# A change to a kernel

A Trainium2 kernel in raw Bass. Each change is traced through the code before it is run; then its result is given, and at the end why.

## The inputs

From the reference program:

~~~python
kernel_name = 'mk_decoder_preln_d1_seqx_r2_84d666'
~~~

The reference program's inputs, by name, type and shape:

~~~text
x: float32 [16, 100, 512]
ctx_1024: float32 [16, 722, 512]
L0_attn_WQ: float32 [512, 2048]
L0_attn_bQ: float32 [2048]
L0_attn_WK: float32 [512, 512]
L0_attn_bK: float32 [512]
L0_attn_WV: float32 [512, 2048]
L0_attn_bV: float32 [2048]
L0_attn_WO: float32 [512, 512]
L0_attn_bO: float32 [512]
L0_attn_sink_scalars: float32 [64]
L0_attn_v_nulls: float32 [64, 32]
L0_xattn_Wq: float32 [512, 512]
L0_xattn_bq: float32 [512]
L0_xattn_Wk: float32 [512, 512]
L0_xattn_bk: float32 [512]
L0_xattn_Wv: float32 [512, 512]
L0_xattn_bv: float32 [512]
L0_xattn_Wo: float32 [512, 512]
L0_xattn_bo: float32 [512]
L0_ffn_w_freq_real: float32 [512, 512]
L0_ffn_w_freq_imag: float32 [512, 512]
L0_ffn_bias: float32 [512]
~~~

## The kernel

This version passes the check below. Parts that the changes do not touch are left out, as marked.

~~~python
from contextlib import ExitStack
import numpy as np
import concourse.bass as bass
import concourse.mybir as mybir
F32 = mybir.dt.float32
F32R = mybir.dt.float32r
ALU = mybir.AluOpType
ACT = mybir.ActivationFunctionType
AX = mybir.AxisListType
B, T, D, KV = 16, 100, 512, 722
DH, NH, NBR = 32, 16, 4
CC = D // 128
BRANCHES = [(16, 0), (128, 16), (128, 0), (256, 144)]
LIVE = [br for br, (high, low) in enumerate(BRANCHES) if low < T]
NL = len(LIVE)
assert LIVE == list(range(NL)) and NL == NBR - 1
TOPK = 32
SCALE = DH ** -0.5
LN_EPS = 1e-5
RMS_EPS = float(np.finfo(np.float32).eps)
REMOVED = -3.0e38
# ... lines 22 to 24 left out
    def next(self, n=1):
        return At(self.const + n, self.reg, self.factor)
    def count(self, per, k):
        n = self.const * per + k
        return n if self.reg is None else self.reg * (self.factor * per) + n
def need(eng, sem, value):
    if not isinstance(value, int) or value > 0:
        eng.wait_ge(sem, value)
def settle(eng):
    eng.nop(nofuse=True)
class Order:
    def __init__(self, eng, sem):
        self.eng, self.sem, self.n = eng, sem, 0
    def mark(self, ins):
        ins.then_inc(self.sem, 1)
        self.n += 1
        return self.n
    def after(self, n):
        self.eng.wait_ge(self.sem, n)
# ... lines 44 to 56 left out
def spectral_program(nc, A, M):
    FOLDS = ("pp", "mp", "pm", "mm")
    even, pairs, odd = slice(0, D // 2 + 1), slice(1, D // 2), slice(D // 2 + 1, D)
    with ExitStack() as ctx:
        sb = lambda n, s, d=F32: ctx.enter_context(nc.sbuf_tensor("sp_" + n, s, d))
        sem = lambda n: ctx.enter_context(nc.semaphore("sp_" + n))
        W = {n: sb("W" + n, [128, CC, D]) for n in FOLDS}
        Y = W["pp"]
        G, X = sb("G", [128, CC, D]), sb("X", [128, CC, D])
# ... lines 66 to 121 left out
def self_program(nc, A, x1_dram):
    NQ = NL * D
    NQK = NQ + D
    QB = NQK // D
    HEADS = NQK // DH
    QC = NQK // 128
    HK = 4
    PV = HK * NL * (DH + 1)
    RING = NH * NL * T // D
    SV = 2
    with ExitStack() as ctx:
        sb = lambda n, s, d=F32: ctx.enter_context(nc.sbuf_tensor("sa_" + n, s, d))
        ps = lambda n, s: ctx.enter_context(nc.psum_tensor("sa_" + n, s, F32))
        sem = lambda n: ctx.enter_context(nc.semaphore("sa_" + n))
# ... lines 136 to 139 left out
        ident = sb("ident", [128, 128])
        cos, sin = sb("cos", [T, DH // 2]), sb("sin", [T, DH // 2])
        bias_qk, bias_o = sb("bias_qk", [T, NQK]), sb("bias_o", [T, D])
        bv3, vn3, es3, k3, r3, cb = (sb(n, [128, CC]) for n in ("bv3", "vn3", "es3", "k3", "r3", "cb"))
        bvl = sb("bvl", [128, NL, CC])
        xin, xn, xres, x1 = (sb(n, [T, D]) for n in ("xin", "xn", "xres", "x1"))
        stats, mv, rstd = sb("stats", [T, 6]), sb("mv", [T, 2]), sb("rstd", [T, 1])
        xT = sb("xT", [128, CC, T])
# ... lines 148 to 150 left out
        minus_half, step = sb("minus_half", [T, HEADS]), sb("step", [1, 1])
        tmp = sb("tmp", [T, NQ])
        qkTh, qkTl = sb("qkTh", [128, QC, T], F32R), sb("qkTl", [128, QC, T], F32R)
        E = sb("E", [128, NH, NL, T])
        V = sb("V", [T + 1, NH, NL, DH + 1])
        rden = sb("rden", [T, NH * NL])
        ctxr, ctxT = sb("ctxr", [T, D]), sb("ctxT", [128, CC, T])
# ... lines 158 to 172 left out
        s_mm, e_ready, masked = sem("s_mm"), sem("e_ready"), sem("masked")
        pv_mm, pv_used, ctx_ready = sem("pv_mm"), sem("pv_used"), sem("ctx_ready")
        cT_mm, cT_ready, y_mm, x1_ready = sem("cT_mm"), sem("cT_ready"), sem("y_mm"), sem("x1_ready")
# ... lines 176 to 228 left out
        def _(pool):
# ... lines 230 to 237 left out
            order = Order(pool, pool_order)
# ... lines 239 to 241 left out
            def body(b, cur, prev, nxt):
# ... lines 243 to 249 left out
                for g in range(QB + 1):
                    if cur and g < NH // 4:
                        pool.wait_ge(e_ready, b.count(NH, 4 * g + 4))
                        order.mark(pool.tensor_tensor(step[:, :], minus_half[0:1, 0:1], minus_half[0:1, 0:1], ALU.mult))
                        for br in LIVE:
# ... lines 255 to 257 left out
                            for base, sign in windows:
                                order.after(order.n)
                                ins = pool.affine_select(
# ... lines 261 to 273 left out
        def _(act):
# ... lines 275 to 319 left out
        def _(dve):
# ... lines 321 to 324 left out
            order = Order(dve, dve_order)
# ... lines 326 to 350 left out
            def body(b, cur, prev, nxt):
# ... lines 352 to 375 left out
                if nxt:
# ... lines 377 to 380 left out
                    for n in range(QB + 1):
                        if n < QB:
                            dve.wait_ge(qk_mm, bn.count(QB, n + 1))
                            dve.tensor_tensor(qk[:, D * n:D * n + D], pp[0:T, qk_bank(n), :],
                                              bias_qk[:, D * n:D * n + D], ALU.add).then_inc(qk_ready, 1)
                        if n:
                            part = ss[:, NH * (n - 1):NH * n]
                            dve.wait_ge(sq_ready, bn.count(QB, n))
                            ins = dve.tensor_reduce(part, rq3[:, NH * (n - 1):NH * n, :], AX.X, ALU.add)
                            if n <= NL:
                                then(ins)
                                ins = dve.tensor_scalar(part, part, 1.0 / DH, RMS_EPS, ALU.mult, ALU.add)
                            ins.then_inc(ss_ready, 1)
                    need(dve, v3_mm, b.count(1, 1))
                    dve.tensor_reduce(xsum[:, :], xT[:, :, :], AX.X, ALU.add).then_inc(sum_ready, 1)
# ... lines 396 to 402 left out
                    dve.tensor_tensor(second, second, t3, ALU.add).then_inc(roped, 1)
                if cur:
# ... lines 405 to 407 left out
                    dve.tensor_tensor(out3[:, :], out3[:, :], cb[:, :], ALU.add).then_inc(out3_ready, 1)
# ... lines 409 to 416 left out
                    for k in range(4):
                        ins = dve.tensor_tensor(t4[:, k], pv[:, k, :, 0:DH],
                                                rden[:, n4 * k:n4 * k + n4].unsqueeze(2).broadcast_to((T, n4, DH)), ALU.mult)
                        ins.then_inc(pv_used, 1)
# ... lines 421 to 424 left out
                    dve.tensor_tensor(c3, c3, t5[:, 2], ALU.add).then_inc(ctx_ready, 1)
# ... lines 426 to 428 left out
        def _(pe):
            pe.wait_ge(lo_made, CC * QB)
            def body(b, cur, prev, nxt):
# ... lines 432 to 464 left out
                if prev:
# ... lines 466 to 468 left out
                    last.then_inc(y_mm, 1)
# ... lines 470 to 477 left out
                for n in range(QB):
                    if cur:
                        for h in range(4 * n, 4 * n + 4):
                            if h < 4:
                                need(pe, pv_used, b.count(4, 0))
                            else:
                                pe.wait_ge(e_ready, b.count(NH, h - 3))
# ... lines 485 to 487 left out
                            split3(pe, heads(pq[0:T, h % 4, 0:NL * T], NL), k(qkTh), k(qkTl), q(qkTh), q(qkTl),
                                   True, True).then_inc(s_mm, 1)
                    if nxt:
# ... lines 491 to 496 left out
                        cols = slice(D * n, D * n + D)
# ... lines 498 to 509 left out
                if cur:
# ... lines 511 to 514 left out
                    for h in range(NH):
                        for br in range(NL):
                            at = ((h % HK) * NL + br) * (DH + 1)
# ... lines 518 to 521 left out
class Tile:
    REST = 4 * T - 3 * 128
    def __init__(self, i):
        self.i = i
        self.rest = i == 12
        self.g, self.t = divmod(i, 3)
        self.rows = 4 * self.REST if self.rest else 128
        self.dims = 128 if self.rest else 2 * DH
    def blocks(self):
        if self.rest:
            return [(DH * g, slice(self.REST * g, self.REST * (g + 1)), 3 * DH, g, slice(T - self.REST, T))
                    for g in range(4)]
        out = []
        for n in range(2):
            h = self.t + n
            lo, hi = max(128 * self.t, T * h), min(128 * self.t + 128, T * h + T)
            out.append((DH * n, slice(lo - 128 * self.t, hi - 128 * self.t), DH * h, self.g, slice(lo - T * h, hi - T * h)))
        return out
def cross_program(nc, A, M, x1_dram, out_dram):
    NT = 13
    STEPS = [[Tile(i) for i in range(NT)][2 * s:2 * s + 2] for s in range(7)]
    TILES = [t for s in STEPS for t in s]
    KC = 6
    HALF = 3 * 128
    HALVES = [(0, HALF), (HALF, KV - HALF)]
    KEY0 = [128 * k for k in range(KC - 1)] + [KV - 128]
    SPLIT = 150
    RING = 4
# ... lines 550 to 554 left out
    with ExitStack() as ctx:
        sb = lambda n, s, d=F32: ctx.enter_context(nc.sbuf_tensor("ca_" + n, s, d))
        ps = lambda n, s: ctx.enter_context(nc.psum_tensor("ca_" + n, s, F32))
        sem = lambda n: ctx.enter_context(nc.semaphore("ca_" + n))
        chunks = lambda t, n: t.rearrange("p (c d) -> p c d", c=n)
        WkH, WkL, WvH, WvL = (sb(n, [128, CC, D], F32R) for n in ("WkH", "WkL", "WvH", "WvL"))
        WqT, WoT = sb("WqT", [128, CC, D]), sb("WoT", [128, CC, D])
        ident = sb("ident", [128, 128])
# ... lines 563 to 569 stand in the diff
        KH = [sb(f"KH{p}", [128, CC, KV], F32R) for p in range(2)]
        KL = [sb(f"KL{p}", [128, CC, KV], F32R) for p in range(2)]
        V = [sb(f"V{p}", [128, KC, D]) for p in range(2)]
        QH, QL = sb("QH", [128, CC, 4 * T], F32R), sb("QL", [128, CC, 4 * T], F32R)
# ... lines 574 to 585 stand in the diff
        stats, mv, rstd = sb("stats", [T, 6]), sb("mv", [T, 2]), sb("rstd", [T, 1])
        xT = sb("xT", [128, CC, T])
# ... lines 588 to 593 stand in the diff
        ctx_in, x_in, x2_free = sem("ctx_in"), sem("x_in"), sem("x2_free")
        ctx_hi, ctx_lo = sem("ctx_hi"), sem("ctx_lo")
        kv_mm, kv_out, k_hi, k_lo = sem("kv_mm"), sem("kv_out"), sem("k_hi"), sem("k_lo")
        var1_ready, rstd1_ready, xn1_ready, x1T_mm, x1T_ready = (
            sem(n) for n in ("var1_ready", "rstd1_ready", "xn1_ready", "x1T_mm", "x1T_ready"))
        var2_ready, rstd2_ready, xn2_ready, x2T_mm, x2T_ready = (
            sem(n) for n in ("var2_ready", "rstd2_ready", "xn2_ready", "x2T_mm", "x2T_ready"))
# ... lines 601 to 609 stand in the diff
                 (ident[:, :], A["ident"]), (tail_keys[:, :], A["tail_keys"]),
                 (bq[:, :], A["xbq"]), (bk[:, :], A["xbk"]), (bv[:, :], A["xbv"]),
                 (bias_o[:, :], A["xbo"][0:1, :].broadcast_to((T, D))),
                 (bias_f[:, :], A["ffn_bias"][0:1, :].broadcast_to((T, D)))]
        WSPLIT = [(A["WkT"], WkH, WkL, c) for c in range(CC)] + [(A["WvT"], WvH, WvL, c) for c in range(CC)]
        def ring(t, b_par):
            return (t.i + 2 * b_par) % RING
        def before(b, t, n):
            if t.i >= n:
                return b, t.i - n
            return b.next(-1), ({0: 10, 1: 11, 2: 12, 3: 9}[t.i] if n == 4 else NT - n + t.i)
# ... lines 621 to 631 left out
        def tiles_at(s, b, par, tiles, prev, nxt):
            nb, np_ = b.next(1), 1 - par
            pb = b.next(-1)
            cur = [(b, par, t) for t in STEPS[s]] if tiles else []
            if s:
                last = [(b, par, t) for t in STEPS[s - 1]] if tiles else []
            else:
                last = [(pb, 1 - par, t) for t in STEPS[6]] if prev else []
            if s < 6:
                coming = [(b, par, t) for t in STEPS[s + 1]] if tiles else []
# ... lines 642 to 651 stand in the diff
            return [(b.next(), 1 - par, n) for n in PLAN[s][part]] if nxt else []
        block = ctx.enter_context(nc.Block())
        @block.sync
        def _(sp):
# ... lines 656 to 662 stand in the diff
                for piece in range(2):
                    need(sp, ctx_hi, b.next().count(4, 2 * half + piece))
                    need(sp, ctx_lo, b.next().count(4, 2 * half + piece))
                    src = A["ctxT"][bass.ds(i, 1), 256 * piece:256 * piece + 256, k0:k0 + kn]
                    sp.dma_start(raw[:, :, 0:kn], src.rearrange("o (c p) k -> p (o c) k", p=128)).then_inc(ctx_in, 16)
            def body(b, par, tiles, prev, nxt):
                if nxt:
# ... lines 670 to 672 left out
                    sp.dma_start(xin[:, :], batch_of(x1_dram, b, 1)).then_inc(x_in, 16)
                    load_context(b, 1)
                if prev:
                    sp.wait_ge(out_ready, b.count(1, 0))
                    sp.dma_start(batch_of(out_dram, b, -1), x2[:, :]).then_inc(x2_free, 16)
            sp.sem_inc(x2_free, 16)
            each_batch(sp, body)
            sp.wait_ge(x2_free, 16 * B + 16)
        @block.gpsimd
        def _(pool):
            for t in (QH[:, :, :], QL[:, :, :], RH[:, :], RL[:, :]):
# ... lines 684 to 689 stand in the diff
                k0, kn = HALVES[half]
                i = 4 * half + g
                pool.wait_ge(k_hi, bn.count(8, i + 1))
                pool.tensor_tensor(KL[pn][:, g, k0:k0 + kn], K32[:, 0:kn],
                                   KH[pn][:, g, k0:k0 + kn].bitcast(F32), ALU.subtract).then_inc(k_lo, 1)
            def context_low(bn, piece):
                kn, cs = HALVES[piece // 2][1], slice(2 * (piece % 2), 2 * (piece % 2) + 2)
                if piece % 2 == 0:
                    need(pool, kv_mm, bn.count(NSL, 7 * (piece // 2)))
# ... lines 699 to 735 stand in the diff
            pe.wait_ge(bias_ready, 1)
            pe.wait_ge(w_lo, len(WSPLIT))
            def project(bn, pn, n):
                half, kind, k = SLICES[n]
                k0, kn = HALVES[half]
                if n % 7 == 0:
                    pe.wait_ge(ctx_lo, bn.count(4, 2 * half + 2))
                need(pe, kv_out, bn.count(NSL, n - 1))
                for c in range(CC):
                    if kind == "K":
                        cols = slice(128 * k, 128 * k + 128)
                        last = split3(pe, pF[:, n % 2, 0:kn], WkH[:, c, cols], WkL[:, c, cols],
                                      cH[:, c, 0:kn], cL[:, c, 0:kn], c == 0, c == CC - 1)
                    else:
                        keys = slice(KEY0[k] - k0, KEY0[k] - k0 + 128)
                        last = split3(pe, pF[:, n % 2, :], cH[:, c, keys], cL[:, c, keys],
                                      WvH[:, c, :], WvL[:, c, :], c == 0, c == CC - 1)
                last.then_inc(kv_mm, 1)
            def transposed(x, done):
                for c in range(CC):
# ... lines 756 to 763 stand in the diff
                parts = [(slice(0, 512 - SPLIT), slice(SPLIT, 512)), (slice(512 - SPLIT, KV), slice(512, KV + SPLIT))]
                for keys, cols in parts:
                    out = pS[0:t.rows, cols]
                    if t.rest:
                        for g in range(4):
                            rows = slice(t.rows * g, t.rows * g + t.rows)
                            last = split3(pe, out, RH[:, rows], RL[:, rows], KH[tp][:, g, keys], KL[tp][:, g, keys],
                                          g == 0, g == 3)
                    else:
                        rows = slice(128 * t.t, 128 * t.t + 128)
                        last = split3(pe, out, QH[:, t.g, rows], QL[:, t.g, rows],
                                      KH[tp][:, t.g, keys], KL[tp][:, t.g, keys], True, True)
                last.then_inc(s_mm, 1)
            def weights_T(tb, tp, t):
                pe.wait_ge(p_ready, tb.count(NT, t.i + 1))
                need(pe, pt_ready, tb.count(NT, t.i))
# ... lines 780 to 814 stand in the diff
                    if s == 3 and prev:
                        pe.wait_ge(xn2_ready, b.count(1, 0))
                        transposed(xn, x2T_mm)
                    if s == 4 and prev:
                        pe.wait_ge(x2T_ready, b.count(1, 0))
# ... lines 820 to 853 stand in the diff
                            for c in range(CC):
# ... lines 855 to 872 stand in the diff
                    need(act, kv_mm, bn.count(NSL, 7 * (piece // 2)))
                act.wait_ge(ctx_in, bn.count(64, 16 * (piece + 1)))
                act.activation(cH[:, cs, 0:kn], raw[:, :, 0:kn], ACT.Copy).then_inc(ctx_hi, 1)
            def keep(bn, pn, n):
                half, kind, k = SLICES[n]
                act.wait_ge(kv_mm, bn.count(NSL, n + 1))
                if kind == "V":
                    scale = tail_keys[:, 0:1] if k == KC - 1 else 1.0
                    act.activation(V[pn][:, k, :], pF[:, n % 2, :], ACT.Copy, scale=scale).then_inc(kv_out, 1)
                    return
                k0, kn = HALVES[half]
                i = 4 * half + k
                need(act, k_lo, bn.count(8, i))
                act.activation(K32[:, 0:kn], pF[:, n % 2, 0:kn], ACT.Identity,
                               bias=bk[:, k:k + 1]).then_inc(kv_out, 1)
                act.wait_ge(kv_out, bn.count(NSL, n + 1))
# ... lines 889 to 997 stand in the diff
            dve.tensor_tensor(bias_o[:, :], pX[0:T, :], bias_o[:, :], ALU.add).then_inc(bias_ready, 1)
            def body(b, par, tiles, prev, nxt):
                bn, pb = b.next(), b.next(-1)
                for s in range(7):
                    cur, last, coming = tiles_at(s, b, par, tiles, prev, nxt)
                    n_of = {}
                    for tb, tp, t in cur:
                        r, rows = ring(t, tp), slice(0, t.rows)
                        ob, oi = before(tb, t, RING)
# ... lines 1007 to 1063 stand in the diff
                            dve.wait_ge(x2_free, b.count(16, 0))
                            dve.tensor_tensor(x2[:, :], pX[0:T, :], xb[1 - par][:, :], ALU.add).then_inc(x2_ready, 1)
                            dve.wait_ge(x2_ready, b.count(1, 0))
                            settle(dve)
                        if k == 2 and s == 2 and prev:
                            need(dve, x1T_mm, b.count(1, 1) if nxt or tiles else b.count(1, 0))
# ... lines 1070 to 1076 stand in the diff
                                              ALU.subtract, ALU.mult).then_inc(xn1_ready, 1)
                order.finish()
            each_batch(dve, body)
def program(nc, A, out):
# ... lines 1081 to 1085 left out
def kernel(**inputs):
# ... lines 1087 to 1090 left out
    cols = lambda v: np.ascontiguousarray(v.reshape(-1, 128).T)
# ... lines 1092 to 1103 left out
    same = sine[:, None] == sine[None, :]
# ... lines 1105 to 1127 left out
    A = {k: nc.dram_tensor("in_" + k, v.shape, F32, kind="ExternalInput").ap() for k, v in arrays.items()}
# ... lines 1129 to 1132 left out
~~~

## The check

Each version is built for the chip and then run in the instruction-level simulator with its race detector on. The run must end, and the outputs must be finite and agree with the reference within bounds. A version can fail by a data race, a semaphore race, a deadlock, NaN or inf, wrong values, a read of memory that it has not written, or a refusal by the build. The simulator fills memory that was never written with NaN and refuses most reads of bytes that still belong to an earlier tile. The race detector takes semaphore waits and drains, with what follows from them, as order. Queue order serves between TensorE's matmuls and transposes, except in the row-tile case below; on another engine it does not order a compute instruction's write after an earlier compute instruction's read, whatever the distance. It also counts as data races, when nothing orders them, two engines on one PSUM bank and 32-partition quadrant, reads included; two matmuls from different row tiles of one tiling mode into one bank and quadrant; and two Pool instructions in which different Q7 cores both read or both write the same 16 partitions, the cores being counted from each operand's start partition. A wait on an engine's compute instruction covers its earlier compute instructions. Most reads of SBUF or PSUM bytes last written under another tensor's name are refused, padding included.

## Change 1, to the kernel above

~~~diff
--- before.py
+++ after.py
@@ -563,7 +563,7 @@
         tail_keys = sb("tail_keys", [128, 1])
         bq, bk, bv = (sb(n, [128, CC]) for n in ("bq", "bk", "bv"))
         bias_o, bias_f = sb("bias_o", [T, D]), sb("bias_f", [T, D])
-        minus_half = sb("minus_half", [T, 1])
+        minus_half, minus_one = sb("minus_half", [T, 1]), sb("minus_one", [128, 1])
         raw = sb("raw", [128, 2, HALF])
         cH, cL = sb("cH", [128, CC, HALF], F32R), sb("cL", [128, CC, HALF], F32R)
         K32 = sb("K32", [128, HALF])
@@ -574,12 +574,11 @@
         REST = Tile.REST
         RH, RL = (sb(n, [128, 5 * 4 * REST], F32R) for n in ("RH", "RL"))
         S = [sb(f"S{r}", [128, KV]) for r in range(RING)]
-        E = [sb(f"E{r}", [128, KV]) for r in range(RING)]
-        W = [sb(f"W{r}", [128, KV]) for r in range(2)]
+        W = [sb(f"W{r}", [128, KV]) for r in range(RING)]
         top = [sb(f"top{r}", [128, TOPK]) for r in range(RING)]
         shift, Z, rZ = (sb(n, [128, RING]) for n in ("shift", "Z", "rZ"))
         PT = sb("PT", [128, KC, 128])
-        On = sb("On", [128, 128])
+        NR = sb("NR", [128, 2, T])
         ctxT = sb("ctxT", [128, CC, T])
         xin, xn, x2 = (sb(n, [T, D]) for n in ("xin", "xn", "x2"))
         xb = [sb(f"xb{p}", [T, D]) for p in range(2)]
@@ -588,6 +587,9 @@
         pS, pT = ps("pS", [128, 1024]), ps("pT", [128, 1024])
         pO, pF, pX = ps("pO", [128, 512]), ps("pF", [128, 2, 512]), ps("pX", [128, 512])
         scores = pS[:, SPLIT:SPLIT + KV]
+        NUM, DEN = 0, 2 * T
+        GROUPS = 5
+        PARTS = 2 * (NT - 1) + 1
         setup_in, w_in, w_hi, w_lo = sem("setup_in"), sem("w_in"), sem("w_hi"), sem("w_lo")
         zeroed, bias_mm, bias_ready = sem("zeroed"), sem("bias_mm"), sem("bias_ready")
         dve_order, pool_order, act_order = sem("dve_order"), sem("pool_order"), sem("act_order")
@@ -601,9 +603,10 @@
         xb_ready = sem("xb_ready")
         q_mm, q_ready, q_hi, q_lo = sem("q_mm"), sem("q_ready"), sem("q_hi"), sem("q_lo")
         s_mm, s_ready, shift_ready, e_ready = sem("s_mm"), sem("s_ready"), sem("shift_ready"), sem("e_ready")
+        peaked, removed = sem("peaked"), sem("removed")
         picked, f_ready, z_ready, rz_ready, p_ready = (sem(n) for n in ("picked", "f_ready", "z_ready", "rz_ready", "p_ready"))
-        pt_mm, pt_ready, o_mm, o_ready, ot_mm, ot_ready = (
-            sem(n) for n in ("pt_mm", "pt_ready", "o_mm", "o_ready", "ot_mm", "ot_ready"))
+        pt_mm, pt_ready, o_mm, o_kept, ot_ready = (
+            sem(n) for n in ("pt_mm", "pt_ready", "o_mm", "o_kept", "ot_ready"))
         y_mm, x2_ready, x2f_ready, f_mm, out_ready = (sem(n) for n in ("y_mm", "x2_ready", "x2f_ready", "f_mm", "out_ready"))
         SETUP = [(WqT[:, :, :], A["WqT"].rearrange("(c p) o -> p c o", p=128)),
                  (WoT[:, :, :], A["WoT"].rearrange("(c p) o -> p c o", p=128)),
@@ -642,10 +645,12 @@
             else:
                 coming = [(nb, np_, t) for t in STEPS[0]] if nxt else []
             return cur, last, coming
-        def late_tile(s, b, par, tiles, prev):
-            if s == 0:
-                return [(b.next(-1), 1 - par, STEPS[5][1])] if prev else []
-            return [(b, par, STEPS[s - 2][1])] if s > 1 and tiles else []
+        def parts_done(b, t, before=False):
+            return b.count(PARTS, 2 * t.i if before else min(2 * t.i + 2, PARTS))
+        def group_of(t):
+            if t.rest:
+                return GROUPS - 1
+            return t.g if t.t == 2 else None
         def slices(s, part, b, par, tiles, nxt):
             if s == 0:
                 return [(b, par, n) for n in PLAN[s][part]] if tiles else []
@@ -656,7 +661,7 @@
             for t, a in SETUP:
                 sp.dma_start(t, a).then_inc(setup_in, 16)
             for u, (w, _, _, c) in enumerate(WSPLIT):
-                sp.dma_start(E[u % 4][:, 0:D] if u < 4 else S[u % 4][:, 0:D], w[128 * c:128 * c + 128, :]).then_inc(w_in, 16)
+                sp.dma_start(W[u % 4][:, 0:D] if u < 4 else S[u % 4][:, 0:D], w[128 * c:128 * c + 128, :]).then_inc(w_in, 16)
             def load_context(b, half):
                 k0, kn = HALVES[half]
                 i = b.const + 1 if b.reg is None else b.reg * b.factor + (b.const + 1)
@@ -684,6 +689,7 @@
                 pool.memset(t.bitcast(F32), 0.0).then_inc(zeroed, 1)
             order = Order(pool, pool_order)
             order.mark(pool.memset(minus_half[:, :], -0.5))
+            order.mark(pool.memset(minus_one[:, :], -1.0))
             order.finish()
             def key_low(bn, pn, n):
                 half, _, g = SLICES[n]
@@ -699,37 +705,79 @@
                 pool.wait_ge(ctx_hi, bn.count(4, piece + 1))
                 pool.tensor_tensor(cL[:, cs, 0:kn], raw[:, :, 0:kn], cH[:, cs, 0:kn].bitcast(F32),
                                    ALU.subtract).then_inc(ctx_lo, 1)
+            def shifts(tb, tp, t):
+                r, rows = ring(t, tp), slice(0, t.rows)
+                pool.wait_ge(peaked, tb.count(NT, t.i + 1))
+                settle(pool)
+                pool.tensor_scalar(shift[rows, r:r + 1], top[r][rows, 0:1], -SCALE, None,
+                                   ALU.mult).then_inc(shift_ready, 1)
+            def weights(tb, tp, t):
+                r, rows = ring(t, tp), slice(0, t.rows)
+                ob, oi = before(tb, t, RING)
+                pool.wait_ge(e_ready, tb.count(NT, t.i + 1))
+                pool.wait_ge(f_ready, tb.count(NT, t.i + 1))
+                pool.tensor_tensor(S[r][rows, :], S[r][rows, :], W[r][rows, :], ALU.subtract).then_inc(p_ready, 1)
+                need(pool, o_mm, parts_done(ob, Tile(oi)))
+                pool.wait_ge(z_ready, tb.count(NT, t.i + 1))
+                pool.tensor_tensor(rZ[rows, r:r + 1], Z[rows, r:r + 1], minus_one[rows, :], ALU.pow).then_inc(rz_ready, 1)
+            def place_output(tb, tp, t):
+                n = group_of(t)
+                if n is None or t.rest:
+                    return
+                if n == 0:
+                    need(pool, y_mm, tb.count(1, 0))
+                pool.wait_ge(o_kept, tb.count(GROUPS, n + 1))
+                pool.tensor_tensor(ctxT[:, n, :], NR[:, 0, :], NR[:, 1, :], ALU.mult).then_inc(ot_ready, 1)
+            def query_low(bn):
+                pool.drain()
+                for h in range(4):
+                    rows, cols = slice(DH * h, DH * h + DH), slice(T * h, T * h + T)
+                    pool.wait_ge(q_hi, bn.count(5, h + 1))
+                    need(pool, q_lo, bn.count(5, h))
+                    pool.tensor_tensor(QL[rows, :, cols], xT[rows, :, :], QH[rows, :, cols].bitcast(F32),
+                                       ALU.subtract).then_inc(q_lo, 1)
+                pool.wait_ge(q_hi, bn.count(5, 5))
+                pool.wait_ge(q_lo, bn.count(5, 4))
+                pool.tensor_tensor(chunks(RL[3 * DH:128, :], 4)[:, :, 0:REST], xT[3 * DH:128, :, T - REST:T],
+                                   chunks(RH[3 * DH:128, :], 4)[:, :, 0:REST].bitcast(F32),
+                                   ALU.subtract).then_inc(q_lo, 1)
+                pool.wait_ge(q_lo, bn.count(5, 5))
             def body(b, par, tiles, prev, nxt):
                 bn, pn = b.next(), 1 - par
                 for s in range(7):
                     cur, last, coming = tiles_at(s, b, par, tiles, prev, nxt)
-                    for tb, tp, t in last:
-                        r = ring(t, tp)
-                        pool.wait_ge(f_ready, tb.count(NT, t.i + 1))
-                        pool.tensor_tensor(E[r][0:t.rows, :], E[r][0:t.rows, :], S[r][0:t.rows, :],
-                                           ALU.subtract).then_inc(p_ready, 1)
+                    for x in cur:
+                        shifts(*x)
+                    for x in last:
+                        weights(*x)
                     if s == 2 and prev:
                         pool.wait_ge(var2_ready, b.count(1, 0))
                         pool.tensor_tensor(rstd[:, :], mv[:, 1:2], minus_half[:, :], ALU.pow).then_inc(rstd2_ready, 1)
-                    if s == 3 and prev:
-                        pool.wait_ge(xn2_ready, b.count(1, 0))
-                        pool.tensor_tensor(x2[:, :], x2[:, :], bias_f[:, :], ALU.add).then_inc(x2f_ready, 1)
-                    if s == 4 and nxt:
+                    if s == 3 and nxt:
                         pool.wait_ge(var1_ready, bn.count(1, 1))
                         pool.tensor_tensor(rstd[:, :], mv[:, 1:2], minus_half[:, :], ALU.pow).then_inc(rstd1_ready, 1)
-                        pool.wait_ge(bias_ready, 1)
-                        pool.tensor_tensor(xb[pn][:, :], xin[:, :], bias_o[:, :], ALU.add).then_inc(xb_ready, 1)
                     if s in (0, 1, 3, 4) and nxt:
                         context_low(bn, 2 * (s // 3) + s % 3)
                     for x in slices(s, 0, b, par, tiles, nxt) + slices(s, 1, b, par, tiles, nxt):
                         if SLICES[x[2]][1] == "K":
                             key_low(*x)
+                    for x in last:
+                        place_output(*x)
+                    if s == 3 and prev:
+                        pool.wait_ge(xn2_ready, b.count(1, 0))
+                        pool.tensor_tensor(x2[:, :], x2[:, :], bias_f[:, :], ALU.add).then_inc(x2f_ready, 1)
+                    if s == 4 and nxt:
+                        pool.wait_ge(bias_ready, 1)
+                        pool.wait_ge(xn1_ready, bn.count(1, 1))
+                        pool.tensor_tensor(xb[pn][:, :], xin[:, :], bias_o[:, :], ALU.add).then_inc(xb_ready, 1)
+                    if s == 5 and nxt:
+                        query_low(bn)
                 order.finish()
             each_batch(pool, body)
         @block.tensor
         def _(pe):
             pe.wait_ge(setup_in, 16 * len(SETUP))
-            pe.wait_ge(zeroed, 5)
+            pe.wait_ge(zeroed, 6)
             for c in range(CC):
                 last = pe.matmul(pX[0:T, :], xT[:, c, :], WoT[:, c, :], start=c == 0, stop=c == CC - 1)
             last.then_inc(bias_mm, 1)
@@ -756,8 +804,8 @@
                     last = pe.transpose(pX[:, T * c:T * c + T], x[:, 128 * c:128 * c + 128], ident[0:T, 0:T])
                 last.then_inc(done, 1)
             def score(tb, tp, t):
-                if t.i == 0:
-                    pe.wait_ge(q_lo, tb.count(5, 5))
+                if t.i == 0 or t.rest:
+                    pe.wait_ge(q_lo, tb.count(5, 5 if t.rest else 4))
                 if t.t == 0 or t.rest:
                     pe.wait_ge(k_lo, tb.count(8, 5 + min(t.g, 3)))
                 need(pe, s_ready, tb.count(NT, t.i))
@@ -780,35 +828,53 @@
                 settle(pe)
                 for k in range(KC):
                     last = pe.transpose(pT[:, 128 * k:128 * k + t.rows],
-                                        E[ring(t, tp)][0:t.rows, KEY0[k]:KEY0[k] + 128], ident[0:t.rows, 0:t.rows])
+                                        S[ring(t, tp)][0:t.rows, KEY0[k]:KEY0[k] + 128], ident[0:t.rows, 0:t.rows])
                 last.then_inc(pt_mm, 1)
             def values(tb, tp, t):
+                r = ring(t, tp)
                 pe.wait_ge(pt_ready, tb.count(NT, t.i + 1))
-                need(pe, ot_ready, tb.count(NT, t.i))
+                pe.wait_ge(rz_ready, tb.count(NT, t.i + 1))
                 if t.i == 0:
                     pe.wait_ge(kv_out, tb.count(NSL, NSL))
+                if t.rest:
+                    pe.wait_ge(o_kept, tb.count(GROUPS, 3))
+                elif t.t == 0:
+                    need(pe, o_kept, tb.count(GROUPS, max(t.g - 1, 0)))
+                settle(pe)
+                if t.rest:
+                    n = t.rows
+                    pe.matmul(pO[3 * DH:128, DEN:DEN + n], rZ[0:n, r:r + 1].broadcast_to((n, DH)), ident[0:n, 0:n],
+                              start=True, stop=True)
+                    for g in range(4):
+                        at = NUM + REST * g
+                        for k in range(KC):
+                            last = pe.matmul(pO[3 * DH:128, at:at + REST], V[tp][:, k, 128 * g + 3 * DH:128 * g + 128],
+                                             PT[:, k, REST * g:REST * g + REST], start=k == 0, stop=k == KC - 1)
+                    last.then_inc(o_mm, 1)
+                    return
+                at = T * (t.g % 2)
+                for _, cols, to, g, q in t.blocks():
+                    pe.matmul(pO[to:to + DH, DEN + at + q.start:DEN + at + q.stop],
+                              rZ[:, r:r + 1].broadcast_to((128, DH)), ident[:, cols], start=True, stop=True)
                 for k in range(KC):
-                    if t.rest:
-                        rhs = V[tp][:, k, :].rearrange("p (g h d) -> p g h d", g=4, h=4)[:, :, 3, :]
-                    else:
-                        h = 4 * t.g + t.t
-                        rhs = V[tp][:, k, DH * h:DH * h + t.dims]
-                    out = pO[0:t.rows, 0:t.dims]
-                    if t.rest:
-                        out = out.rearrange("p (g d) -> p g d", g=4)
-                    last = pe.matmul(out, PT[:, k, 0:t.rows], rhs, start=k == 0, stop=k == KC - 1)
-                last.then_inc(o_mm, 1)
-            def output_T(tb, tp, t):
-                pe.wait_ge(o_ready, tb.count(NT, t.i + 1))
-                settle(pe)
-                pe.transpose(pO[0:t.dims, 256:256 + t.rows], On[0:t.rows, 0:t.dims],
-                             ident[0:t.rows, 0:t.rows]).then_inc(ot_mm, 1)
+                    for _, cols, to, g, q in t.blocks():
+                        last = pe.matmul(pO[to:to + DH, NUM + at + q.start:NUM + at + q.stop],
+                                         V[tp][:, k, 128 * g + to:128 * g + to + DH], PT[:, k, cols],
+                                         start=k == 0, stop=k == KC - 1)
+                        if k == KC - 1:
+                            last.then_inc(o_mm, 1)
             def body(b, par, tiles, prev, nxt):
                 bn = b.next()
                 for s in range(7):
                     cur, last, coming = tiles_at(s, b, par, tiles, prev, nxt)
+                    if coming:
+                        score(*coming[0])
+                    for x in slices(s, 0, b, par, tiles, nxt):
+                        project(*x)
+                    if last:
+                        weights_T(*last[0])
                     if s == 1 and prev:
-                        pe.wait_ge(ot_ready, b.count(NT, 0))
+                        pe.wait_ge(ot_ready, b.count(GROUPS, 0))
                         for c in range(CC):
                             ins = pe.matmul(pX[0:T, :], ctxT[:, c, :], WoT[:, c, :], start=c == 0, stop=c == CC - 1)
                         ins.then_inc(y_mm, 1)
@@ -820,34 +886,18 @@
                         for c in range(CC):
                             ins = pe.matmul(pX[0:T, :], xT[:, c, :], M[:, c, :], start=c == 0, stop=c == CC - 1)
                         ins.then_inc(f_mm, 1)
-                    if coming and s < 6:
-                        score(*coming[0])
-                    for x in late_tile(s, b, par, tiles, prev):
-                        values(*x)
-                    for x in slices(s, 0, b, par, tiles, nxt):
+                    for x in slices(s, 1, b, par, tiles, nxt):
                         project(*x)
                     if last:
-                        weights_T(*last[0])
-                    for x in late_tile(s, b, par, tiles, prev):
-                        output_T(*x)
-                    if s < 6 and len(coming) > 1:
+                        values(*last[0])
+                    if len(coming) > 1:
                         score(*coming[1])
                     if s == 5 and nxt:
                         need(pe, out_ready, b.count(1, 0))
                         pe.wait_ge(xn1_ready, bn.count(1, 1))
                         transposed(xn, x1T_mm)
-                    if last:
-                        values(*last[0])
-                    if s == 6 and coming:
-                        score(*coming[0])
                     if len(last) > 1:
                         weights_T(*last[1])
-                    if s == 6 and coming:
-                        score(*coming[1])
-                    if s == 5 and last:
-                        output_T(*last[0])
-                    for x in slices(s, 1, b, par, tiles, nxt):
-                        project(*x)
                     if s == 5 and nxt:
                         pe.wait_ge(x1T_ready, bn.count(1, 1))
                         for o in range(CC):
@@ -855,18 +905,18 @@
                                 ins = pe.matmul(pX[:, T * o:T * o + T], WqT[:, c, 128 * o:128 * o + 128], xT[:, c, :],
                                                 start=c == 0, stop=c == CC - 1)
                         ins.then_inc(q_mm, 1)
-                    if s != 5 and last:
-                        output_T(*last[0])
+                    if len(last) > 1:
+                        values(*last[1])
             each_batch(pe, body)
         @block.scalar
         def _(act):
             for u, (_, wh, _, c) in enumerate(WSPLIT):
-                src = E[u % 4] if u < 4 else S[u % 4]
+                src = W[u % 4] if u < 4 else S[u % 4]
                 act.wait_ge(w_in, 16 * len(WSPLIT))
                 act.activation(wh[:, c, :], src[:, 0:D], ACT.Copy).then_inc(w_hi, 1)
             act.wait_ge(setup_in, 16 * len(SETUP))
             act.wait_ge(w_lo, len(WSPLIT))
-            act.wait_ge(zeroed, 5)
+            act.wait_ge(zeroed, 6)
             def context_high(bn, piece):
                 kn, cs = HALVES[piece // 2][1], slice(2 * (piece % 2), 2 * (piece % 2) + 2)
                 if piece % 2 == 0:
@@ -889,109 +939,96 @@
                 act.activation(KH[pn][:, k, k0:k0 + kn], K32[:, 0:kn], ACT.Copy).then_inc(k_hi, 1)
             def exps_left(tb, tp, t):
                 r, rows = ring(t, tp), slice(0, t.rows)
+                ob, oi = before(tb, t, RING)
                 act.wait_ge(picked, tb.count(NT, t.i + 1))
-                act.wait_ge(e_ready, tb.count(NT, t.i + 1))
-                act.activation(S[r][rows, :], W[(t.i + tp) % 2][rows, :], ACT.Exp, bias=shift[rows, r:r + 1],
+                act.wait_ge(shift_ready, tb.count(NT, t.i + 1))
+                act.activation(W[r][rows, :], W[r][rows, :], ACT.Exp, bias=shift[rows, r:r + 1],
                                scale=SCALE).then_inc(f_ready, 1)
+                need(act, rz_ready, ob.count(NT, oi + 1))
                 act.activation(top[r][rows, :], top[r][rows, :], ACT.Exp, bias=shift[rows, r:r + 1],
                                scale=SCALE, accum_out=Z[rows, r:r + 1]).then_inc(z_ready, 1)
             def exps(tb, tp, t):
                 r, rows = ring(t, tp), slice(0, t.rows)
-                ob, oi = before(tb, t, RING)
-                need(act, pt_mm, ob.count(NT, oi + 1))
+                act.wait_ge(removed, tb.count(NT, t.i + 1))
                 act.wait_ge(shift_ready, tb.count(NT, t.i + 1))
-                act.activation(E[r][rows, :], S[r][rows, :], ACT.Exp, bias=shift[rows, r:r + 1],
+                act.activation(S[r][rows, :], S[r][rows, :], ACT.Exp, bias=shift[rows, r:r + 1],
                                scale=SCALE).then_inc(e_ready, 1)
             def keep_scores(tb, tp, t):
                 ob, oi = before(tb, t, RING)
-                need(act, p_ready, ob.count(NT, oi + 1))
+                need(act, pt_mm, ob.count(NT, oi + 1))
                 act.wait_ge(s_mm, tb.count(NT, t.i + 1))
                 act.activation(S[ring(t, tp)][0:t.rows, :], scores[0:t.rows, :], ACT.Copy).then_inc(s_ready, 1)
             def keep_weights_T(tb, tp, t):
-                need(act, o_mm, tb.count(NT, t.i))
+                need(act, o_mm, parts_done(tb, t, before=True))
                 act.wait_ge(pt_mm, tb.count(NT, t.i + 1))
                 act.activation(PT[:, :, 0:t.rows], chunks(pT[:, 0:KC * 128], KC)[:, :, 0:t.rows],
                                ACT.Copy).then_inc(pt_ready, 1)
-            def normalise(tb, tp, t):
-                r = ring(t, tp)
-                act.wait_ge(rz_ready, tb.count(NT, t.i + 1))
-                act.wait_ge(o_mm, tb.count(NT, t.i + 1))
-                need(act, ot_mm, tb.count(NT, t.i))
-                act.activation(On[0:t.rows, 0:t.dims], pO[0:t.rows, 0:t.dims], ACT.Copy,
-                               scale=rZ[0:t.rows, r:r + 1]).then_inc(o_ready, 1)
-            def place_output(tb, tp, t):
-                if t.i == 0:
-                    need(act, y_mm, tb.count(1, 0))
-                act.wait_ge(ot_mm, tb.count(NT, t.i + 1))
-                for p, cols, to, g, q in t.blocks():
-                    ins = act.activation(ctxT[to:to + DH, g, q], pO[p:p + DH, 256 + cols.start:256 + cols.stop], ACT.Copy)
-                ins.then_inc(ot_ready, 1)
+            def keep_output(tb, tp, t):
+                n = group_of(t)
+                if n is None:
+                    return
+                need(act, ot_ready, tb.count(GROUPS, n))
+                act.wait_ge(o_mm, parts_done(tb, t))
+                src = pO[:, 0:4 * T].rearrange("p (a g q) -> p a g q", a=2, g=2)[:, :, n % 2, :]
+                out = NR[:, :, :]
+                if t.rest:
+                    src, out = (x[3 * DH:128, :, 0:4 * REST] for x in (src, out))
+                act.activation(out, src, ACT.Copy).then_inc(o_kept, 1)
             def body(b, par, tiles, prev, nxt):
                 bn, pn = b.next(), 1 - par
                 for s in range(7):
                     cur, last, coming = tiles_at(s, b, par, tiles, prev, nxt)
                     for x in last:
                         exps_left(*x)
-                    if s == 6 and nxt:
+                    for x in cur:
+                        exps(*x)
+                    if s in (1, 4) and nxt:
+                        context_high(bn, 2 * (s // 3) + 1)
+                    for x in slices(s, 0, b, par, tiles, nxt):
+                        keep(*x)
+                    if last:
+                        keep_weights_T(*last[0])
+                    if coming:
+                        keep_scores(*coming[0])
+                    if s == 3 and prev:
+                        act.wait_ge(x2T_mm, b.count(1, 0))
+                        act.activation(xT[:, :, :], chunks(pX[:, 0:CC * T], CC), ACT.Copy).then_inc(x2T_ready, 1)
+                    for x in slices(s, 1, b, par, tiles, nxt):
+                        keep(*x)
+                    if s == 5 and nxt:
+                        act.wait_ge(x1T_mm, bn.count(1, 1))
+                        act.activation(xT[:, :, :], chunks(pX[:, 0:CC * T], CC), ACT.Copy).then_inc(x1T_ready, 1)
+                    if last:
+                        keep_output(*last[0])
+                    if len(last) > 1:
+                        keep_weights_T(*last[1])
+                    if len(coming) > 1:
+                        keep_scores(*coming[1])
+                    if s == 5 and nxt:
                         act.wait_ge(q_mm, bn.count(1, 1))
                         for c in range(CC):
                             act.activation(xT[:, c, :], pX[:, T * c:T * c + T], ACT.Identity,
                                            bias=bq[:, c:c + 1]).then_inc(q_ready, 1)
-                        need(act, s_mm, b.count(NT, NT))
+                        need(act, s_mm, b.count(NT, NT if tiles else 0))
                         act.wait_ge(q_ready, bn.count(CC, CC))
                         for h in range(4):
                             rows = slice(DH * h, DH * h + DH)
                             act.activation(QH[rows, :, T * h:T * h + T], xT[rows, :, :], ACT.Copy).then_inc(q_hi, 1)
                         act.activation(chunks(RH[3 * DH:128, :], 4)[:, :, 0:REST], xT[3 * DH:128, :, T - REST:T],
                                        ACT.Copy).then_inc(q_hi, 1)
-                    for x in cur:
-                        exps(*x)
-                    if s == 3 and prev:
-                        act.wait_ge(x2T_mm, b.count(1, 0))
-                        act.activation(xT[:, :, :], chunks(pX[:, 0:CC * T], CC), ACT.Copy).then_inc(x2T_ready, 1)
-                    if s in (1, 4) and nxt:
-                        context_high(bn, 2 * (s // 3) + 1)
-                    if coming and s < 6:
-                        keep_scores(*coming[0])
-                    for x in late_tile(s, b, par, tiles, prev):
-                        normalise(*x)
-                    for x in slices(s, 0, b, par, tiles, nxt):
-                        keep(*x)
-                    if last:
-                        keep_weights_T(*last[0])
-                    for x in late_tile(s, b, par, tiles, prev):
-                        place_output(*x)
-                    if s == 0 and nxt:
-                        context_high(bn, 0)
-                    if s < 6 and len(coming) > 1:
-                        keep_scores(*coming[1])
-                    if s == 5 and nxt:
-                        act.wait_ge(x1T_mm, bn.count(1, 1))
-                        act.activation(xT[:, :, :], chunks(pX[:, 0:CC * T], CC), ACT.Copy).then_inc(x1T_ready, 1)
-                    if last:
-                        normalise(*last[0])
-                    if s == 6 and coming:
-                        keep_scores(*coming[0])
                     if len(last) > 1:
-                        keep_weights_T(*last[1])
-                    if s == 6 and coming:
-                        keep_scores(*coming[1])
-                    if s == 5 and last:
-                        place_output(*last[0])
-                    for x in slices(s, 1, b, par, tiles, nxt):
-                        keep(*x)
-                    if s != 5 and last:
-                        place_output(*last[0])
-                    if s == 3 and nxt:
-                        context_high(bn, 2)
+                        keep_output(*last[1])
+                    if s in (0, 3) and nxt:
+                        context_high(bn, 2 * (s // 3))
             each_batch(act, body)
         @block.vector
         def _(dve):
             order = Order(dve, dve_order)
+            dve.memset(pO[:, :], 0.0).then_inc(zeroed, 1)
             dve.wait_ge(setup_in, 16 * len(SETUP))
             dve.tensor_copy(xT[:, :, :], bv[:, :].unsqueeze(2).broadcast_to((128, CC, T))).then_inc(zeroed, 1)
             for u, (_, wh, wl, c) in enumerate(WSPLIT):
-                src = E[u % 4] if u < 4 else S[u % 4]
+                src = W[u % 4] if u < 4 else S[u % 4]
                 dve.wait_ge(w_hi, u + 1)
                 dve.tensor_tensor(wl[:, c, :], src[:, 0:D], wh[:, c, :].bitcast(F32), ALU.subtract).then_inc(w_lo, 1)
             dve.wait_ge(bias_mm, 1)
@@ -1007,57 +1044,49 @@
                         need(dve, z_ready, ob.count(NT, oi + 1))
                         dve.wait_ge(s_ready, tb.count(NT, t.i + 1))
                         settle(dve)
-                        order.after(max(order.n - 2, 0))
-                        n_of[t.i] = order.mark(dve.max(top[r][rows, 0:8], S[r][rows, :]))
-                    for tb, tp, t in cur:
-                        r, rows = ring(t, tp), slice(0, t.rows)
-                        order.after(n_of[t.i])
-                        dve.tensor_scalar(shift[rows, r:r + 1], top[r][rows, 0:1], -SCALE, None,
-                                          ALU.mult).then_inc(shift_ready, 1)
+                        dve.max(top[r][rows, 0:8], S[r][rows, :]).then_inc(peaked, 1)
                     for k in range(TOPK // 8):
                         for tb, tp, t in cur:
-                            r, rows, w = ring(t, tp), slice(0, t.rows), W[(t.i + tp) % 2]
-                            eight = top[r][rows, 8 * k:8 * k + 8]
+                            r, rows = ring(t, tp), slice(0, t.rows)
                             if k:
-                                order.after(n_of[t.i])
-                                n_of[t.i] = order.mark(dve.max(eight, w[rows, :]))
+                                if k == 1:
+                                    dve.wait_ge(removed, tb.count(NT, t.i + 1))
+                                    settle(dve)
+                                else:
+                                    order.after(n_of[t.i])
+                                n_of[t.i] = order.mark(dve.max(top[r][rows, 8 * k:8 * k + 8], W[r][rows, :]))
                         for tb, tp, t in cur:
-                            r, rows, w = ring(t, tp), slice(0, t.rows), W[(t.i + tp) % 2]
+                            r, rows = ring(t, tp), slice(0, t.rows)
                             eight = top[r][rows, 8 * k:8 * k + 8]
                             if k == 0:
-                                ob, oi = before(tb, t, 2)
-                                need(dve, f_ready, ob.count(NT, oi + 1))
+                                ob, oi = before(tb, t, RING)
+                                need(dve, p_ready, ob.count(NT, oi + 1))
+                                dve.wait_ge(peaked, tb.count(NT, t.i + 1))
                                 settle(dve)
+                                dve.match_replace(W[r][rows, :], eight, S[r][rows, :], REMOVED).then_inc(removed, 1)
+                                continue
                             order.after(n_of[t.i])
-                            ins = dve.match_replace(w[rows, :], eight, (w if k else S[r])[rows, :], REMOVED)
+                            ins = dve.match_replace(W[r][rows, :], eight, W[r][rows, :], REMOVED)
                             if k == TOPK // 8 - 1:
                                 ins.then_inc(picked, 1)
                             else:
                                 n_of[t.i] = order.mark(ins)
                         if k == 0:
-                            for tb, tp, t in last:
-                                r, rows = ring(t, tp), slice(0, t.rows)
-                                dve.wait_ge(z_ready, tb.count(NT, t.i + 1))
-                                dve.reciprocal(rZ[rows, r:r + 1], Z[rows, r:r + 1]).then_inc(rz_ready, 1)
                             if s == 2 and prev:
                                 row_stats(dve, order, x2[:, :], stats[:, :], mv[:, :], var2_ready)
-                            if s == 4 and nxt:
+                            if s == 3 and nxt:
                                 dve.wait_ge(x_in, bn.count(16, 16))
                                 row_stats(dve, order, xin[:, :], stats[:, :], mv[:, :], var1_ready)
                         if k == 1 and s == 4 and prev:
                             dve.wait_ge(f_mm, b.count(1, 0))
                             dve.wait_ge(x2f_ready, b.count(1, 0))
                             dve.tensor_tensor(x2[:, :], pX[0:T, :], x2[:, :], ALU.add).then_inc(out_ready, 1)
-                        if k == 1 and s == 6 and nxt:
-                            for h in range(4):
-                                rows, cols = slice(DH * h, DH * h + DH), slice(T * h, T * h + T)
-                                dve.wait_ge(q_hi, bn.count(5, h + 1))
-                                dve.tensor_tensor(QL[rows, :, cols], xT[rows, :, :], QH[rows, :, cols].bitcast(F32),
-                                                  ALU.subtract).then_inc(q_lo, 1)
-                            dve.wait_ge(q_hi, bn.count(5, 5))
-                            dve.tensor_tensor(chunks(RL[3 * DH:128, :], 4)[:, :, 0:REST], xT[3 * DH:128, :, T - REST:T],
-                                              chunks(RH[3 * DH:128, :], 4)[:, :, 0:REST].bitcast(F32),
-                                              ALU.subtract).then_inc(q_lo, 1)
+                        if k == 2 and s == 0 and prev:
+                            dve.wait_ge(ot_ready, b.count(GROUPS, -1))
+                            dve.wait_ge(o_kept, b.count(GROUPS, 0))
+                            rest = [chunks(NR[3 * DH:128, i, 0:4 * REST], 4) for i in range(2)]
+                            dve.tensor_tensor(ctxT[3 * DH:128, :, T - REST:T], rest[0], rest[1],
+                                              ALU.mult).then_inc(ot_ready, 1)
                         if k == 2 and s == 1 and prev:
                             dve.wait_ge(y_mm, b.count(1, 0))
                             dve.wait_ge(xb_ready, b.count(1, 0))
@@ -1070,7 +1099,7 @@
                             dve.wait_ge(rstd2_ready, b.count(1, 0))
                             dve.tensor_scalar(xn[:, :], x2[:, :], mv[:, 0:1], rstd[:, :],
                                               ALU.subtract, ALU.mult).then_inc(xn2_ready, 1)
-                        if k == 2 and s == 4 and nxt:
+                        if k == 2 and s == 3 and nxt:
                             need(dve, x2T_mm, b.count(1, 0))
                             dve.wait_ge(rstd1_ready, bn.count(1, 1))
                             dve.tensor_scalar(xn[:, :], xin[:, :], mv[:, 0:1], rstd[:, :],
~~~

### Trace

1. Hunks in order.
 - Buffers: `E` and `On` go, `W` grows to four, `NR [128,2,T]` and `minus_one` arrive.
 - Names: `NUM`, `DEN`=200, `GROUPS`=5, `PARTS`=25; semaphores `peaked`, `removed`, `o_kept` added; `o_ready`, `ot_mm` dropped.
 - `late_tile` becomes `parts_done`/`group_of`; weight staging moves from `E` to `W`.
 - Pool takes `shifts`, `weights`, `place_output`, `query_low`; rstd1 moves to s=3.
 - PE: `zeroed` 6, transposes read `S`, `values` writes pO transposed, body reordered.
 - ACT: in-place exponentials, `keep_output`, body reordered.
 - DVE: memset of pO, `peaked`/`removed` chain, rest product, xn1 at s=3.

2. Setup. Is `zeroed` 6 reachable? Pool's four memsets, the `xT` copy and `dve.memset(pO...)` make 6. Staging in `W` is read by DVE under `w_lo`, then DVE itself writes `W` in `match_replace`. ACT waits `w_lo` 8 before any `s_ready`, and DVE waits `s_ready` first, so that write is ordered. SBUF shrinks: four E tiles leave, two W tiles and 800 bytes arrive.

3. Output geometry. Tile 0 blocks: head 0 q 0..100, head 1 q 0..28. Tile 1: head 1 q 28..100, head 2 q 0..56. Tile 2: head 2 q 56..100, head 3 q 0..84. Each goes to `pO[to:to+DH, ...]`, columns 100*(g%2), with DEN 200 higher. The rest tile (64 rows) writes quadrant 3, columns 0..64 and 200..264. The DEN product is `rZ` broadcast times identity, so out[m,j]=rZ[j]. Head 3 columns 84..100 are only ever the memset's zeros, finite, and DVE's rest product replaces them in ctxT later.

4. Do the interleaved groups destroy each other's written-bits? The two blocks of a tile lie in different quadrants, and the Trainium skill's PSUM page says a first matmul clears bits per bank and quadrant, not data. Within one quadrant the groups run one after another. DEN for the rest contracts over 64 rows and the others over 128, which are different tiling modes. No partial sum is lost.

5. PSUM bank conflict: pO is one bank and groups alternate columns. Tile 3 needs only `o_kept` 5b+0 while ACT may be copying group 0. Does PE write pO during that read? ACT issues `keep_output(*last[0])` for tile 2, then `keep_weights_T(*last[1])` for tile 3; PE's `values(3)` waits `pt_ready` 4, whose increment covers the earlier copy. Tile 5 is copied at the end of s=3, before ACT's tile 6 transpose copy; tile 11 before tile 12's; tile 12 before the next tile 0's. In the other direction `keep_output` waits `parts_done`: tile 2 is 6, tile 12 is min(26,25)=25. Every copy is fenced from both sides.

6. Softmax chain on slot r. DVE max waits `z_ready` of the tile four back, then `peaked`; `match_replace` waits `p_ready` of that tile and gives `removed`; ACT overwrites S after `removed` and `shift_ready`; Pool subtracts after `e_ready` and `f_ready`; PE transposes after `p_ready`; ACT refills S after `pt_mm`. Z is rewritten after `rz_ready`, rZ after `o_mm`. The map {0:10, 1:11, 2:12, 3:9} agrees with the ring: tile 12 at slot 2par meets next batch's tile 2 at 2par. Later rounds use `removed`, then `order.after`, so each max finds a finished W. `shift` is rewritten only after `peaked`, which follows `z_ready`.

7. Pool cores. `query_low` starts operands at 32h, so core 0 serves partitions usually served by another core. `pool.drain()` precedes it, each h waits `q_lo` h, RL waits 4, and the function ends with a wait for 5. Every other new Pool operand starts at 0, and the rest product that starts at 96 is on DVE. That hazard is closed.

8. NR and `ot_ready`. Pool makes 4 increments, DVE the fifth after waiting 5b-1; Pool's next group 0 waits `y_mm`, which waits 5b. So increments are totally ordered. NR is refilled only after `ot_ready` n.

9. Deadlock at s=0. DVE at k=2 waits `o_kept` 5b; that needs `values(12)`, which needs Pool's weights(12). Pool first does shifts(0,1), available from DVE's first maxes. ACT's exps need `removed`, given at k=0. The cycle does not close.

10. Deadlock at s=3 and s=5. At s=3 DVE k=2 waits `x2T_mm`; PE reaches it after weights_T(4), whose `p_ready` Pool gives before `rstd1_ready`. Pool's `context_low(2)` waits ACT's end of s=3, which needs `ot_ready` 1, from Pool's s=2. At s=5 q's matmul precedes `values(9)` and ACT copies tile 9's weights before waiting `q_mm`. Pool's `place_output(8)` waits a copy issued before the query block. At s=6 `score(0)` now precedes the projections and waits `k_lo` 5; `PLAN` is left out, so that first second-half K slice by s=5 cannot be read, though its context is ready at s=4.

11. Statistics. row_stats at s=3 rewrites `mv` after xn2 read it on DVE at s=2, k=2. The k=3 round waits on its max, issued after xn2, covering that read. Pool's rstd1 write waits `var1_ready`, which follows. `xin` is read by Pool after `xn1_ready`, later than the DMA wait. xn1 overwrites `xn` only after `x2T_mm`.

12. xT: RL's read is not covered by q_lo 4 at `score(0)`. Does ACT's s=3 overwrite race? Pool waits `q_lo` 5 before s=6 weights, and PE's later `p_ready` waits carry that to `x2T_mm`.

13. Legality. Pow on Pool is already used for rstd; Pool touches no PSUM; DVE writes fp32 to PSUM. The stride-0 stationary operand is the least supported point; the Trainium skill does not say it is refused.

14. Forecast: the riskiest new access is ACT's copy of pO beside PE's next group in the same bank, closed by `pt_ready` issued after the copy. No fault follows from the printed lines; `PLAN` and the broadcast operand remain as doubts. A pass is expected.

Verdict before the run: it passes the check (chance of passing: 80 in 100).

### Result

The version passed the check. It also gave the right result on a Trainium2 chip.

## Why change 1 passed

A near version failed with a data race:

~~~text
RaceCondition: Serialization hazard (Pool instruction with Q7 core 2 reading SBUF partitions 32-47 then Pool instruction with Q7 core 0 reading SBUF partitions 32-47): the earlier instruction is Pool instruction #464 and engine Pool is only synchronized with Pool instructions through #463 when the current instruction issues; two Q7 cores both reading, or both writing, the same 16 SBUF partitions at the same time can corrupt data and hang the Pool engine (seen on trn2 hardware). Make the Pool engine wait for the earlier instruction's completion before it issues the current one.
Earlier instruction:
[cut]
~~~

From that version to this one:

~~~diff
--- before.py
+++ after.py
@@ -723,25 +723,24 @@
             def place_output(tb, tp, t):
                 n = group_of(t)
-                if n is None:
+                if n is None or t.rest:
                     return
                 if n == 0:
                     need(pool, y_mm, tb.count(1, 0))
                 pool.wait_ge(o_kept, tb.count(GROUPS, n + 1))
-                if t.rest:
-                    out = ctxT[3 * DH:128, :, T - REST:T]
-                    a, c = (chunks(NR[3 * DH:128, i, 0:4 * REST], 4) for i in range(2))
-                else:
-                    out, a, c = ctxT[:, n, :], NR[:, 0, :], NR[:, 1, :]
-                pool.tensor_tensor(out, a, c, ALU.mult).then_inc(ot_ready, 1)
+                pool.tensor_tensor(ctxT[:, n, :], NR[:, 0, :], NR[:, 1, :], ALU.mult).then_inc(ot_ready, 1)
             def query_low(bn):
+                pool.drain()
                 for h in range(4):
                     rows, cols = slice(DH * h, DH * h + DH), slice(T * h, T * h + T)
                     pool.wait_ge(q_hi, bn.count(5, h + 1))
+                    need(pool, q_lo, bn.count(5, h))
                     pool.tensor_tensor(QL[rows, :, cols], xT[rows, :, :], QH[rows, :, cols].bitcast(F32),
                                        ALU.subtract).then_inc(q_lo, 1)
                 pool.wait_ge(q_hi, bn.count(5, 5))
+                pool.wait_ge(q_lo, bn.count(5, 4))
                 pool.tensor_tensor(chunks(RL[3 * DH:128, :], 4)[:, :, 0:REST], xT[3 * DH:128, :, T - REST:T],
                                    chunks(RH[3 * DH:128, :], 4)[:, :, 0:REST].bitcast(F32),
                                    ALU.subtract).then_inc(q_lo, 1)
+                pool.wait_ge(q_lo, bn.count(5, 5))
             def body(b, par, tiles, prev, nxt):
                 bn, pn = b.next(), 1 - par
@@ -1083,4 +1082,10 @@
                             dve.wait_ge(x2f_ready, b.count(1, 0))
                             dve.tensor_tensor(x2[:, :], pX[0:T, :], x2[:, :], ALU.add).then_inc(out_ready, 1)
+                        if k == 2 and s == 0 and prev:
+                            dve.wait_ge(ot_ready, b.count(GROUPS, -1))
+                            dve.wait_ge(o_kept, b.count(GROUPS, 0))
+                            rest = [chunks(NR[3 * DH:128, i, 0:4 * REST], 4) for i in range(2)]
+                            dve.tensor_tensor(ctxT[3 * DH:128, :, T - REST:T], rest[0], rest[1],
+                                              ALU.mult).then_inc(ot_ready, 1)
                         if k == 2 and s == 1 and prev:
                             dve.wait_ge(y_mm, b.count(1, 0))
~~~

The weakest place is `query_low`, new on Pool. Its loop `rows = slice(DH * h, DH * h + DH)` starts operands at partitions 0, 32, 64 and 96, while in the present version Pool's work outside `query_low` starts at 0. Cores are counted from the start partition, so core 0 serves 32-47 at h = 1, where a start-0 instruction has core 2 serve it.

The near version's message shows this pair: core 2 reading 32-47, then core 0 reading 32-47, with Pool synchronized only through #463. The second instruction is very likely the h = 1 subtraction. The first, #464, must be a start-0 operation reaching partition 32 or beyond; the h = 0 subtraction stops at 31. Which one it was, the message does not name.

The present version puts `pool.drain()` first, then `need(pool, q_lo, bn.count(5, h))` per head, a wait for 4 before the RL subtraction and a wait for 5 after it. Earlier, inner and later Pool work is thereby ordered. The rest tile's product, starting at `3 * DH`, moves to DVE, so the only shifted starts left on Pool are those inside `query_low`.

The deciding rule comes from the message: Pool must wait for the earlier instruction's completion. The Trainium skill's GPSIMD page agrees that consecutive Pool instructions are no barrier between cores.

The trace in hindsight. The forecast was right. Step 7 decided it: it names the shifted operand starts and quotes the drain and the `q_lo` waits for h, 4 and 5, which are lines the near version lacked. Step 14 ranks the pO copy as riskiest, but step 7 had closed the risk that the near run shows.



Step 5 does not list tile 8's copy; it is fenced like tile 2's, by tile 9's `pt_ready`. Step 10 rested on the left-out `PLAN`; the pass settles that no deadlock arises at `score(0)`. Step 13's doubt about the stride-0 stationary operand is settled too: the build took it and the chip gave the right result.

To carry over. When work with operands starting at partitions 32, 64 or 96 moves onto Pool, check for a completion wait or drain on Pool before it, between its instructions and after it, against start-0 instructions on the same partitions.
